# Reordered head schedule (V, Q and X steps), bias construction shared between GpSimd and Vector, and weight and bias prefetch across the head boundary

A Trainium2 kernel in raw Bass, reviewed for correctness before it was run.

## The reference

~~~python
import numpy as np
import jax
import jax.numpy as jnp
def _softmax(x, axis=-1):
    return jax.nn.softmax(x, axis=axis)
def _gelu(x):
    return jax.nn.gelu(x, approximate=True)
def _silu(x):
    return jax.nn.silu(x)
def _sigmoid(x):
    return jax.nn.sigmoid(x)
def _layernorm(x, axis=-1, eps=1e-05):
    m = jnp.mean(x, axis=axis, keepdims=True)
    v = jnp.var(x, axis=axis, keepdims=True)
    return (x - m) / jnp.sqrt(v + eps)
def _scatter_add(tgt, idx, src, axis=0):
    return tgt.at[idx].add(src)
def _segment_sum(src, seg, n):
    return jax.ops.segment_sum(src, seg, n)
kernel_name = 'mk_adj_resnorm_d1_adj_r2_0a16bd'
def setup_inputs(seed: int=0):
    np.random.seed(seed)
    _w = jnp.asarray
    def _rec_inputs():
        import jax
        import jax.numpy as jnp
        _gk = jax.random.key(seed)
        x = -0.000929 + 1 * jax.random.normal(jax.random.fold_in(_gk, 1), (2048, 256), jnp.float32)
        _w = (1.0 + jnp.arange(2048, dtype=jnp.float32)) ** (-0.5)
        _w = _w / _w.mean()
        _pij = jnp.clip(0.000976562 * _w[:, None] * _w[None, :], 0.0, 1.0)
        _a = jax.random.uniform(jax.random.fold_in(_gk, 2), (2048, 2048)) < _pij
        _af = _a.astype(jnp.float32)
        _af = _af * jax.random.uniform(jax.random.fold_in(_gk, 3), (2048, 2048), jnp.float32, 0.05, 5.22011)
        adj = _af
        return (x, adj)
    x, adj = _rec_inputs()
    def _L0_gnn_setup():
        import jax, jax.numpy as jnp
        import numpy as np
        N = 1024
        HID = 256
        H = 8
        key = jax.random.key(seed)
        ks = jax.random.split(key, 8)
        x = jax.random.normal(ks[0], (N, HID), dtype=jnp.float32)
        sp = jax.random.normal(ks[1], (N, N), dtype=jnp.float32)
        zero_mask = jax.random.uniform(ks[2], (N, N)) < 0.2
        spatial_encoding = jnp.where(zero_mask, 0.0, sp)
        edge_encoding = jax.random.normal(ks[3], (N, N), dtype=jnp.float32)
        s = 1.0 / np.sqrt(HID)
        Wq = jax.random.normal(ks[4], (HID, HID * H), dtype=jnp.float32) * s
        Wk = jax.random.normal(ks[5], (HID, HID * H), dtype=jnp.float32) * s
        Wv = jax.random.normal(ks[6], (HID, HID * H), dtype=jnp.float32) * s
        Wout = jax.random.normal(ks[7], (HID * H, HID), dtype=jnp.float32) * (1.0 / np.sqrt(HID * H))
        return {'x': x, 'spatial_encoding': spatial_encoding, 'edge_encoding': edge_encoding, 'Wq': Wq, 'Wk': Wk, 'Wv': Wv, 'Wout': Wout}
    _L0_gnn_all = _L0_gnn_setup()
    _L0_gnn_in = {k: v for k, v in _L0_gnn_all.items() if k in ('Wq', 'Wk', 'Wv', 'Wout')}
    del _L0_gnn_all
    return {'x': x, 'adj': adj, 'L0_gnn_Wq': _L0_gnn_in['Wq'], 'L0_gnn_Wk': _L0_gnn_in['Wk'], 'L0_gnn_Wv': _L0_gnn_in['Wv'], 'L0_gnn_Wout': _L0_gnn_in['Wout']}
def reference(x, adj, L0_gnn_Wq, L0_gnn_Wk, L0_gnn_Wv, L0_gnn_Wout):
    import jax
    import jax.numpy as jnp
    def _L0_gnn_ref(x, spatial_encoding, edge_encoding, Wq, Wk, Wv, Wout):
        import jax, jax.numpy as jnp
        import numpy as np
        N = 1024
        HID = 256
        H = 8
        n, d = x.shape
        h = Wq.shape[1] // d
        scale = d ** (-0.5)
        q = (x @ Wq).reshape(h, n, d)
        k = (x @ Wk).reshape(h, n, d)
        v = (x @ Wv).reshape(h, n, d)
        a = jnp.einsum('hnd,hmd->hnm', q, k) * scale
        a = a + spatial_encoding + edge_encoding
        mask = spatial_encoding == 0.0
        a = jnp.where(mask, -1000000.0, a)
        a = jax.nn.softmax(a, axis=-1)
        a = jnp.where(mask, 0.0, a)
        out = jnp.einsum('hnm,hmd->hnd', a, v)
        out = out.transpose(1, 0, 2).reshape(n, h * d)
        return out @ Wout
    x = _layernorm(x + _L0_gnn_ref(x, adj, adj, L0_gnn_Wq, L0_gnn_Wk, L0_gnn_Wv, L0_gnn_Wout), axis=-1)
    return x
_drawn_inputs = setup_inputs
def setup_inputs(seed=0):
    import zlib
    import numpy as np
    out = dict(_drawn_inputs(seed))
    spreads = {}
    factors = {}
    for name, (base, spread) in spreads.items():
        noise = np.random.default_rng([zlib.crc32(name.encode()), seed]).standard_normal(out[name].shape)
        drawn = base * np.exp(spread * noise) if base else spread * noise
        out[name] = jnp.asarray(drawn.astype(out[name].dtype))
    for name, factor in factors.items():
        out[name] = (out[name] * factor).astype(out[name].dtype)
    return out
~~~

## The kernel before

This version passed the check below.

~~~python
from contextlib import ExitStack
import numpy as np
import concourse.bass as bass
from concourse import mybir
ALU = mybir.AluOpType
ACT = mybir.ActivationFunctionType
AX = mybir.AxisListType
F32 = mybir.dt.float32
F32R = mybir.dt.float32r
P = 128
HIDDEN = 256
HEADS = 8
N = 2048
ROWS = N // HEADS
BLOCKS = N // ROWS
KC = HIDDEN // P
TILES = N // P
GROUP = 4
GROUPS = TILES // GROUP
GN = GROUP * P
BANK = 512
CHUNKS = N // BANK
HALF = N // 2
HJ = HALF // BLOCKS
EPS = 1e-5
MASKED = -1.0e6
BIG = -(2.0 ** 100)
NONE = -1.0e38
Q_SCALE = HIDDEN ** -0.5 / 2
UNITS = ([("v", c) for c in range(BLOCKS)] + [("q", c) for c in range(2, BLOCKS)]
         + [("k", c) for c in range(BLOCKS)] + [("q", c) for c in range(2)])
NU = len(UNITS)
AHEAD = list(range(NU - BLOCKS - 2, NU))
RING = 6
RAW = 3
SPLIT = 2
BIAS = 4
PT = 3
MASKS = 2
def schedule():
    steps = []
    for g in range(GROUPS):
        units = iter(range(BLOCKS))
        for i in range(GROUP):
            for m in range(CHUNKS):
                steps.append(("score", g, i, m))
                if g == 0 and m % 2:
                    steps.append(("unit", next(units)))
        if g == 0:
            steps.append(("wout",))
        if g < GROUPS - 1:
            steps += [("unit", BLOCKS + 2 * g), ("unit", BLOCKS + 2 * g + 1)]
        else:
            steps += [("x", kc) for kc in range(KC)]
        if g:
            steps += [("out", g - 1, b) for b in range(2)]
        ahead = iter(AHEAD if g == GROUPS - 1 else [])
        steps += [("turn", g, j) for j in range(PT - 1)]
        for j in range(TILES):
            if j + PT - 1 < TILES:
                steps.append(("turn", g, j + PT - 1))
            steps.append(("weigh", g, j))
            if j % 2 and j < TILES:
                steps += [("unit", k) for k in [next(ahead, None)] if k is not None]
        steps += [("unit", k) for k in ahead]
    return steps + [("out", GROUPS - 1, b) for b in range(2)]
HEAD = schedule()
START = [("x", kc) for kc in range(KC)] + [("unit", k) for k in AHEAD]
HANDED = ("score", "unit", "x", "out", "turn")
HALVED = ("unit", "x", "turn")
def numbers(steps, kinds):
    return {s: n for n, s in enumerate([s for s in steps if s[0] in kinds])}
BANK_NO, START_BANK_NO = numbers(HEAD, HANDED), numbers(START, HANDED)
HI_NO, START_HI_NO = numbers(HEAD, HALVED), numbers(START, HALVED)
BANKS, START_BANKS = len(BANK_NO), len(START_BANK_NO)
HIS, START_HIS = len(HI_NO), len(START_HI_NO)
START_UNITS = len(AHEAD)
assert BANKS % RING == 0 and START_BANKS % RING == 0 and NU % RAW == 0 and NU % SPLIT == 0
def build(nc, x, adj, wq, wk, wv, wout, out):
    adj_rows = adj.rearrange("(s p c) m -> c s p m", p=P, c=BLOCKS)
    x_rows = x.rearrange("(s p c) d -> c p s d", p=P, c=BLOCKS)
    out_rows = out.rearrange("(s p c) d -> c p s d", p=P, c=BLOCKS)
    weights = {"q": wq, "k": wk, "v": wv}
    bias_kept = nc.dram_tensor("bias_kept", (TILES, P, N), F32, kind="Internal").ap()
    with ExitStack() as ctx:
        def sb(name, shape, dt=F32):
            return ctx.enter_context(nc.sbuf_tensor(name, shape, dt))
        def sem(name):
            return ctx.enter_context(nc.semaphore(name))
        kt = sb("kt", [P, 2, KC, N], F32R)
        vv = sb("vv", [P, 2, TILES, HIDDEN], F32R)
        qt = sb("qt", [P, 2, KC, GN], F32R)
        xt = sb("xt", [P, 2, KC, ROWS], F32R)
        pt = sb("pt", [P, PT, 2, GN], F32R)
        ot = sb("ot", [P, 2, KC, GN], F32R)
        w_split = sb("w_split", [P, SPLIT, 2, KC, HIDDEN], F32R)
        wout_split = sb("wout_split", [P, 2, KC, HIDDEN], F32R)
        w_raw = sb("w_raw", [P, RAW, KC, HIDDEN])
        wout_raw = sb("wout_raw", [P, KC, HIDDEN])
        x_raw = sb("x_raw", [P, ROWS // P, HIDDEN])
        bias = sb("bias", [P, BIAS, N])
        mask = sb("mask", [P, MASKS, HALF])
        probs = sb("probs", [P, GROUP, N])
        y = sb("y", [P, TILES, HIDDEN])
        ident = sb("ident", [P, P])
        maxima = sb("maxima", [P, CHUNKS])
        top = sb("top", [P, 1])
        shift = sb("shift", [P, GROUP])
        masked_sum = sb("masked_sum", [P, TILES, 2])
        unmasked = sb("unmasked", [P, 1])
        floor = sb("floor", [P, TILES])
        masked = sb("masked", [P, TILES])
        exp_sum = sb("exp_sum", [P, GROUP])
        masked_arg = sb("masked_arg", [P, GROUP])
        masked_exp = sb("masked_exp", [P, GROUP])
        masked_part = sb("masked_part", [P, GROUP])
        denom = sb("denom", [P, GROUP])
        inv_denom = sb("inv_denom", [P, GROUP])
        stats = sb("stats", [P, TILES, 6])
        moments = sb("moments", [P, TILES, 2])
        var_eps = sb("var_eps", [P, TILES])
        std = sb("std", [P, TILES])
        inv_std = sb("inv_std", [P, TILES])
        ring = ctx.enter_context(nc.psum_tensor("ring", [P, RING, BANK], F32))
        ot_acc = ctx.enter_context(nc.psum_tensor("ot_acc", [P, KC, BANK], F32))
        y_loaded = sem("y_loaded")
        x_loaded = sem("x_loaded")
        wout_loaded = sem("wout_loaded")
        wout_hi_ready = sem("wout_hi_ready")
        wout_ready = sem("wout_ready")
        w_loaded = [sem(f"w_loaded{s}") for s in range(RAW)]
        w_hi_ready = sem("w_hi_ready")
        w_ready = sem("w_ready")
        adj_loaded = [sem(f"adj_loaded{s}") for s in range(4)]
        mask_ready = sem("mask_ready")
        mask_counted = sem("mask_counted")
        bias_ready = sem("bias_ready")
        bias_stored = [sem(f"bias_stored{s}") for s in range(2)]
        bias_loaded = [sem(f"bias_loaded{s}") for s in range(BIAS)]
        bias_used = sem("bias_used")
        ident_ready = sem("ident_ready")
        bank_full = sem("bank_full")
        bank_free = sem("bank_free")
        hi_ready = sem("hi_ready")
        shift_ready = sem("shift_ready")
        exp_ready = sem("exp_ready")
        masked_arg_ready = sem("masked_arg_ready")
        masked_exp_ready = sem("masked_exp_ready")
        ot_full = sem("ot_full")
        ot_hi_ready = sem("ot_hi_ready")
        ot_ready = sem("ot_ready")
        step = sem("step")
        first_step = sem("first_step")
        pool_step = sem("pool_step")
        dve_gate = sem("dve_gate")
        var_ready = sem("var_ready")
        std_ready = sem("std_ready")
        out_ready = sem("out_ready")
        stored = sem("stored")
        def bank_no(h, s):
            return START_BANK_NO[s] + 1 if h is None else h * BANKS + (START_BANKS + BANK_NO[s] + 1)
        def hi_no(h, s):
            return START_HI_NO[s] + 1 if h is None else h * HIS + (START_HIS + HI_NO[s] + 1)
        def unit_no(h, k):
            return AHEAD.index(k) + 1 if h is None else h * NU + (START_UNITS + k + 1)
        def unit_slot(h, k, slots):
            return (AHEAD.index(k) if h is None else START_UNITS + k) % slots
        def unit_loads(h, k):
            n = AHEAD.index(k) if h is None else START_UNITS + k
            return (n // RAW + 1) * 16 if h is None else h * (NU // RAW * 16) + (n // RAW + 1) * 16
        def bank_of(h, s):
            return ring[:, (START_BANK_NO if h is None else BANK_NO)[s] % RING, :]
        def two(ap):
            return ap.rearrange("p (a b) -> p a b", a=2)
        def split_of(h, s):
            if s[0] == "x":
                return [xt[:, part, s[1], :] for part in range(2)], bank_of(h, s)[:, 0:ROWS], 1.0
            if s[0] == "turn":
                return [pt[:, s[2] % PT, part, :] for part in range(2)], bank_of(h, s), 1.0
            kind, c = UNITS[s[1]]
            if kind == "k":
                dst = [kt[:, part, :, c * ROWS:(c + 1) * ROWS] for part in range(2)]
            elif kind == "v":
                dst = [vv[:, part, 2 * c:2 * c + 2, :] for part in range(2)]
            else:
                dst = [qt[:, part, :, c % 2 * ROWS:(c % 2 + 1) * ROWS] for part in range(2)]
            return dst, two(bank_of(h, s)), Q_SCALE if kind == "q" else 1.0
        def tile_ends(s):
            return s[0] == "score" and s[3] == CHUNKS - 1
        def bias_slot(first, t):
            return bias[:, t % 2 if first else t % BIAS, :]
        def adj_slot(k):
            return bias[:, 2 + k % 4 // 2, k % 2 * HALF:(k % 2 + 1) * HALF]
        block = ctx.enter_context(nc.Block())
        @block.sync
        def _(sp):
            def load_x(first_row):
                sp.dma_start(x_raw[:, :, :], x[bass.ds(first_row, ROWS), :].rearrange(
                    "(s p) d -> p s d", p=P)).then_inc(x_loaded, 16)
            def load_unit(h, k):
                kind, c = UNITS[k]
                sp.wait_ge(w_ready, unit_no(h, k))
                sp.dma_start(w_raw[:, unit_slot(h, k, RAW), :, :], weights[kind].rearrange(
                    "(k p) n -> p k n", p=P)[:, :, c * HIDDEN:(c + 1) * HIDDEN]
                             ).then_inc(w_loaded[unit_slot(h, k, RAW)], 16)
            def load_adj(k):
                if k >= 4:
                    sp.wait_ge(bias_ready, k - 3)
                sp.dma_start(adj_slot(k), adj_rows[k // 4, k // 2 % 2, :, k % 2 * HALF:(k % 2 + 1) * HALF]
                             ).then_inc(adj_loaded[k % 4], 16)
            def store_bias(t):
                sp.wait_ge(bias_ready, 2 * t + 2)
                sp.dma_start(bias_kept[t], bias_slot(True, t)).then_inc(bias_stored[t % 2], 16)
            def load_bias(h, t):
                sp.wait_ge(bias_used, h * TILES + t + 1)
                sp.dma_start(bias_slot(False, t), bias_kept[t]).then_inc(bias_loaded[t % BIAS], 16)
            def head(h, first):
                if not first:
                    for t in range(BIAS):
                        load_bias(h, t)
                sp.wait_ge(bank_full, h * BANKS + START_BANKS)
                load_x(((h + 1) % HEADS) * ROWS)
                sp.wait_ge(wout_ready, h + 1)
                sp.dma_start(wout_raw[:, :, :], wout[bass.ds(h * HIDDEN, HIDDEN), :].rearrange(
                    "(k p) n -> p k n", p=P)).then_inc(wout_loaded, 16)
                for k in range(RAW + SPLIT):
                    load_unit(h, k)
                for s in HEAD:
                    if s[0] == "unit" and s[1] + RAW + SPLIT < NU:
                        load_unit(h, s[1] + RAW + SPLIT)
                    if tile_ends(s):
                        t = GROUP * s[1] + s[2]
                        if first:
                            store_bias(t)
                            if t + 2 < TILES:
                                load_adj(2 * t + 4)
                                load_adj(2 * t + 5)
                        elif t + BIAS < TILES:
                            load_bias(h, t + BIAS)
            load_x(0)
            for n, k in enumerate(AHEAD):
                load_unit(None, k)
                if n in (2, 3, 4, 5):
                    load_adj(n - 2)
            for c in range(BLOCKS):
                sp.dma_start(y[:, 2 * c:2 * c + 2, :], x_rows[c]).then_inc(y_loaded, 16)
            head(0, True)
            for s in range(2):
                sp.wait_ge(bias_stored[s], 16 * (TILES // 2))
            sp.wait_ge(bias_used, BIAS + TILES)
            with sp.Fori(1, HEADS) as h:
                head(h, False)
            for c in range(BLOCKS):
                sp.wait_ge(out_ready, c + 1)
                sp.dma_start(out_rows[c], y[:, 2 * c:2 * c + 2, :]).then_inc(stored, 16)
            sp.wait_ge(stored, 16 * BLOCKS)
        @block.gpsimd
        def _(pool):
            def lo_unit(h, k):
                s, r = unit_slot(h, k, SPLIT), unit_slot(h, k, RAW)
                pool.wait_ge(w_hi_ready, unit_no(h, k))
                nc.gpsimd.tensor_tensor(w_split[:, s, 1, :, :], w_raw[:, r, :, :],
                                        w_split[:, s, 0, :, :].bitcast(F32), ALU.subtract).then_inc(w_ready, 1)
            def add_bias(t):
                for k in (2 * t, 2 * t + 1):
                    pool.wait_ge(mask_counted, k + 1)
                    if t >= 2 and k % 2 == 0:
                        pool.wait_ge(bias_used, BIAS + t - 1)
                        pool.wait_ge(bias_stored[t % 2], 16 * (t // 2))
                    dst = bias_slot(True, t).rearrange("p (c i) -> p c i", c=BLOCKS)
                    nc.gpsimd.tensor_tensor(
                        dst[:, :, k % 2 * HJ:(k % 2 + 1) * HJ],
                        adj_slot(k).rearrange("p (i c) -> p c i", c=BLOCKS),
                        mask[:, k % MASKS, :].rearrange("p (i c) -> p c i", c=BLOCKS),
                        ALU.add).then_inc(bias_ready, 1)
            def head(h, first):
                for k in range(SPLIT):
                    lo_unit(h, k)
                for s in HEAD:
                    if s[0] == "unit" and s[1] + SPLIT < NU:
                        lo_unit(h, s[1] + SPLIT)
                    elif s[0] == "wout":
                        pool.wait_ge(wout_hi_ready, h + 1)
                        nc.gpsimd.tensor_tensor(wout_split[:, 1, :, :], wout_raw[:, :, :],
                                                wout_split[:, 0, :, :].bitcast(F32), ALU.subtract
                                                ).then_inc(wout_ready, 1)
                    elif first and tile_ends(s) and GROUP * s[1] + s[2] + 2 < TILES:
                        add_bias(GROUP * s[1] + s[2] + 2)
            nc.gpsimd.memset(ident[:, :], 0.0).then_inc(pool_step, 1)
            pool.wait_ge(pool_step, 1)
            nc.gpsimd.affine_select(out=ident[:, :], in_=ident[:, :], compare_op=ALU.not_equal, fill=1.0, base=0,
                                    pattern=[[-1, P]], channel_multiplier=1).then_inc(ident_ready, 1)
            pool.sem_inc(w_ready, RAW)
            pool.sem_inc(wout_ready, 1)
            for n, k in enumerate(AHEAD):
                lo_unit(None, k)
                if n in (4, 8):
                    add_bias(n // 4 - 1)
            head(0, True)
            with pool.Fori(1, HEADS) as h:
                head(h, False)
        @block.scalar
        def _(act):
            def hi_unit(h, k):
                s, r = unit_slot(h, k, SPLIT), unit_slot(h, k, RAW)
                act.wait_ge(w_loaded[r], unit_loads(h, k))
                nc.scalar.activation(w_split[:, s, 0, :, :], w_raw[:, r, :, :], ACT.Copy).then_inc(w_hi_ready, 1)
            def hi_part(h, s):
                dst, src, factor = split_of(h, s)
                act.wait_ge(bank_full, bank_no(h, s))
                nc.scalar.activation(dst[0], src, ACT.Copy, scale=factor).then_inc(hi_ready, 1)
            def count(t):
                for k in (2 * t, 2 * t + 1):
                    act.wait_ge(mask_ready, k + 1)
                    nc.scalar.activation(mask[:, k % MASKS, :], mask[:, k % MASKS, :], ACT.Copy,
                                         accum_out=masked_sum[:, t, k % 2:k % 2 + 1]).then_inc(mask_counted, 1)
            def head(h, first):
                for k in range(SPLIT):
                    hi_unit(h, k)
                for s in HEAD:
                    if s[0] in HALVED:
                        hi_part(h, s)
                    if s[0] == "unit" and s[1] + SPLIT < NU:
                        hi_unit(h, s[1] + SPLIT)
                    elif s[0] == "wout":
                        act.wait_ge(wout_loaded, h * 16 + 16)
                        nc.scalar.activation(wout_split[:, 0, :, :], wout_raw[:, :, :], ACT.Copy
                                             ).then_inc(wout_hi_ready, 1)
                    elif tile_ends(s):
                        g, i = s[1], s[2]
                        t = GROUP * g + i
                        if first and t + 2 < TILES:
                            count(t + 2)
                        act.wait_ge(shift_ready, h * TILES + t + 1)
                        nc.scalar.activation(probs[:, i, :], probs[:, i, :], ACT.Exp, bias=shift[:, i:i + 1],
                                             scale=2.0, accum_out=exp_sum[:, i:i + 1]).then_inc(exp_ready, 1)
                        if i == GROUP - 1:
                            act.wait_ge(masked_arg_ready, h * GROUPS + g + 1)
                            nc.scalar.activation(masked_exp[:, :], masked_arg[:, :], ACT.Exp
                                                 ).then_inc(masked_exp_ready, 1)
                    elif s[0] == "weigh" and s[2] == TILES - 1:
                        for dc in range(KC):
                            act.wait_ge(ot_full, h * (GROUPS * KC) + s[1] * KC + dc + 1)
                            nc.scalar.activation(ot[:, 0, dc, :], ot_acc[:, dc, :], ACT.Copy
                                                 ).then_inc(ot_hi_ready, 1)
            for k in AHEAD[:SPLIT]:
                hi_unit(None, k)
            for n, s in enumerate(START):
                hi_part(None, s)
                if s[0] == "unit" and s[1] + SPLIT < NU:
                    hi_unit(None, s[1] + SPLIT)
                if n in (3, 6):
                    count(n // 3 - 1)
            head(0, True)
            with act.Fori(1, HEADS) as h:
                head(h, False)
            act.wait_ge(var_ready, 1)
            nc.scalar.activation(std[:, :], var_eps[:, :], ACT.Sqrt).then_inc(std_ready, 1)
        @block.tensor
        def _(pe):
            def product(dst, lhs, rhs, first, last):
                nc.tensor.matmul(dst, lhs(1), rhs(0), start=first, stop=False)
                nc.tensor.matmul(dst, lhs(0), rhs(1), start=False, stop=False)
                return nc.tensor.matmul(dst, lhs(0), rhs(0), start=False, stop=last)
            def turn_x(bank, kc):
                for n in range(ROWS // P):
                    last = nc.tensor.transpose(bank[:, n * P:(n + 1) * P], x_raw[:, n, kc * P:(kc + 1) * P],
                                               ident[:, :])
                return last
            def project(h, bank, k):
                pe.wait_ge(w_ready, unit_no(h, k) + RAW)
                w = w_split[:, unit_slot(h, k, SPLIT)]
                for b in range(2):
                    cut = slice(b * P, (b + 1) * P)
                    for kc in range(KC):
                        def of_x(part, cols=slice(0, ROWS)):
                            return xt[:, part, kc, cols]
                        def of_w(part, cols=slice(0, HIDDEN)):
                            return w[:, part, kc, cols]
                        if UNITS[k][0] == "v":
                            last = product(two(bank)[:, b, :], lambda n: of_x(n, cut), of_w, kc == 0, kc == KC - 1)
                        else:
                            last = product(two(bank)[:, b, :], lambda n: of_w(n, cut), of_x, kc == 0, kc == KC - 1)
                return last
            def score(h, first, bank, g, i, m):
                if i == m == 0:
                    if g:
                        pe.wait_ge(bank_free, bank_no(h, ("unit", BLOCKS + 2 * g - 1)) + RING)
                    else:
                        pe.wait_ge(bank_free, h * BANKS + (START_BANKS + RING - (0 if first else 2)))
                for dc in range(KC):
                    last = product(bank, lambda n: qt[:, n, dc, i * P:(i + 1) * P],
                                   lambda n: kt[:, n, dc, m * BANK:(m + 1) * BANK], dc == 0, dc == KC - 1)
                return last
            def out_product(h, bank, g, b):
                if b == 0:
                    pe.wait_ge(ot_ready, h * (GROUPS * KC) + (g + 1) * KC)
                    pe.wait_ge(wout_ready, h + 2)
                for n in range(2):
                    cut = slice((2 * b + n) * P, (2 * b + n + 1) * P)
                    for dc in range(KC):
                        last = product(two(bank)[:, n, :], lambda part: ot[:, part, dc, cut],
                                       lambda part: wout_split[:, part, dc, :], dc == 0, dc == KC - 1)
                return last
            def turn_probs(h, bank, g, j):
                for i in range(GROUP):
                    if j == 0:
                        pe.wait_ge(exp_ready, h * TILES + GROUP * g + i + 1)
                    last = nc.tensor.transpose(bank[:, i * P:(i + 1) * P], probs[:, i, j * P:(j + 1) * P],
                                               ident[:, :])
                return last
            def weigh(h, g, j):
                pe.wait_ge(bank_free, bank_no(h, ("turn", g, j)) + RING)
                for dc in range(KC):
                    last = product(ot_acc[:, dc, :], lambda n: vv[:, n, j, dc * P:(dc + 1) * P],
                                   lambda n: pt[:, j % PT, n, :], j == 0, j == TILES - 1)
                    if j == TILES - 1:
                        last.then_inc(ot_full, 1)
            def run(h, steps, first=True):
                for s in steps:
                    if s[0] in HANDED:
                        bank = bank_of(h, s)
                        pe.wait_ge(bank_free, bank_no(h, s))
                    if s[0] == "x":
                        if s[1] == 0:
                            pe.wait_ge(x_loaded, 16 if h is None else h * 16 + 32)
                        turn_x(bank, s[1]).then_inc(bank_full, 1)
                    elif s[0] == "unit":
                        if s[1] == AHEAD[0]:
                            pe.wait_ge(bank_free, bank_no(h, ("x", KC - 1)) + RING)
                        project(h, bank, s[1]).then_inc(bank_full, 1)
                    elif s[0] == "score":
                        score(h, first, bank, *s[1:]).then_inc(bank_full, 1)
                    elif s[0] == "out":
                        out_product(h, bank, *s[1:]).then_inc(bank_full, 1)
                    elif s[0] == "turn":
                        turn_probs(h, bank, *s[1:]).then_inc(bank_full, 1)
                    elif s[0] == "weigh":
                        weigh(h, *s[1:])
            pe.wait_ge(ident_ready, 1)
            run(None, START)
            run(0, HEAD)
            with pe.Fori(1, HEADS) as h:
                run(h, HEAD, False)
        @block.vector
        def _(dve):
            GROUP_STEPS = 3
            STEPS = GROUPS * GROUP_STEPS
            made = [0]
            def own(ins):
                made[0] += 1
                ins.then_inc(first_step, 1)
                dve.wait_ge(first_step, made[0])
            def lo_part(h, s):
                dst, src, factor = split_of(h, s)
                dve.wait_ge(hi_ready, hi_no(h, s))
                nc.vector.scalar_tensor_tensor(out=dst[1], in0=src, scalar=factor, in1=dst[0].bitcast(F32),
                                               op0=ALU.mult, op1=ALU.subtract).then_inc(bank_free, 1)
            def write_masks(t):
                for k in (2 * t, 2 * t + 1):
                    dve.wait_ge(adj_loaded[k % 4], (k // 4 + 1) * 16)
                    if k >= MASKS:
                        dve.wait_ge(bias_ready, k - MASKS + 1)
                    nc.vector.tensor_scalar(mask[:, k % MASKS, :], adj_slot(k), 0.0, BIG, ALU.is_equal, ALU.mult
                                            ).then_inc(mask_ready, 1)
            def find_floor(t):
                dve.wait_ge(mask_counted, 2 * t + 2)
                own(nc.vector.tensor_scalar(unmasked[:, :], masked_sum[:, t, 0:1], masked_sum[:, t, 1:2], 0.0,
                                            ALU.add, ALU.is_equal))
                own(nc.vector.tensor_scalar(floor[:, t:t + 1], unmasked[:, :], NONE, MASKED / 2, ALU.mult, ALU.min))
            def bias_scores(h, first, s):
                g, i, m = s[1:]
                t = GROUP * g + i
                if m == 0:
                    if first:
                        find_floor(t)
                        dve.wait_ge(bias_ready, 2 * t + 2)
                    else:
                        dve.wait_ge(bias_loaded[t % BIAS], h * (TILES // BIAS * 16)
                                    + (t // BIAS + 1 - TILES // BIAS) * 16)
                dve.wait_ge(bank_full, bank_no(h, s))
                dve.sem_inc(dve_gate, 1)
                cut = slice(m * BANK, (m + 1) * BANK)
                nc.vector.tensor_tensor_reduce(probs[:, i, cut], bank_of(h, s), bias_slot(first, t)[:, cut],
                                               1.0, floor[:, t:t + 1], ALU.add, ALU.max, maxima[:, m:m + 1]
                                               ).then_inc(bank_free, 1)
                if m < CHUNKS - 1:
                    return
                dve.wait_ge(bank_free, bank_no(h, s) + RING)
                nc.vector.tensor_reduce(top[:, :], maxima[:, :], AX.X, ALU.max).then_inc(bias_used, 1)
                dve.wait_ge(bias_used, h * TILES + (t + 1 + BIAS))
                nc.vector.tensor_scalar(shift[:, i:i + 1], top[:, :], -2.0, None, ALU.mult).then_inc(shift_ready, 1)
                if first and t + 2 < TILES:
                    write_masks(t + 2)
                if i == GROUP - 1:
                    dve.wait_ge(shift_ready, h * TILES + GROUP * (g + 1))
                    nc.vector.tensor_scalar(masked_arg[:, :], shift[:, :], MASKED, 0.0, ALU.add, ALU.min
                                            ).then_inc(masked_arg_ready, 1)
            def invert_denominators(h, first, g):
                tiles = slice(GROUP * g, GROUP * (g + 1))
                if first:
                    own(nc.vector.tensor_tensor(masked[:, tiles], masked_sum[:, tiles, 0], masked_sum[:, tiles, 1],
                                                ALU.add))
                    own(nc.vector.tensor_scalar(masked[:, tiles], masked[:, tiles], 1.0 / BIG, None, ALU.mult))
                dve.wait_ge(masked_exp_ready, h * GROUPS + g + 1)
                nc.vector.tensor_tensor(masked_part[:, :], masked[:, tiles], masked_exp[:, :], ALU.mult
                                        ).then_inc(step, 1)
                dve.wait_ge(step, h * STEPS + g * GROUP_STEPS + 1)
                dve.wait_ge(exp_ready, h * TILES + GROUP * (g + 1))
                nc.vector.tensor_tensor(denom[:, :], masked_part[:, :], exp_sum[:, :], ALU.add).then_inc(step, 1)
                dve.wait_ge(step, h * STEPS + g * GROUP_STEPS + 2)
                nc.vector.reciprocal(inv_denom[:, :], denom[:, :]).then_inc(step, 1)
            def add_output(h, s):
                g, b = s[1:]
                dve.wait_ge(step, h * STEPS + (g + 1) * GROUP_STEPS)
                dve.wait_ge(bank_full, bank_no(h, s))
                for n in range(2):
                    i = 2 * b + n
                    rows = y[:, GROUP * g + i, :]
                    last = nc.vector.scalar_tensor_tensor(
                        out=rows, in0=two(bank_of(h, s))[:, n, :], scalar=inv_denom[:, i:i + 1], in1=rows,
                        op0=ALU.mult, op1=ALU.add)
                last.then_inc(bank_free, 1)
            def split_output(h, g):
                for dc in range(KC):
                    dve.wait_ge(ot_hi_ready, h * (GROUPS * KC) + g * KC + dc + 1)
                    nc.vector.scalar_tensor_tensor(out=ot[:, 1, dc, :], in0=ot_acc[:, dc, :], scalar=1.0,
                                                   in1=ot[:, 0, dc, :].bitcast(F32), op0=ALU.mult,
                                                   op1=ALU.subtract).then_inc(ot_ready, 1)
            def head(h, first):
                for s in HEAD:
                    if s[0] in HALVED:
                        lo_part(h, s)
                    elif s[0] == "score":
                        bias_scores(h, first, s)
                    elif s[0] == "out":
                        add_output(h, s)
                    elif s[0] == "weigh" and s[2] == TILES - 1:
                        invert_denominators(h, first, s[1])
                        split_output(h, s[1])
            dve.sem_inc(bank_free, RING)
            dve.sem_inc(bias_used, BIAS)
            for n, s in enumerate(START):
                lo_part(None, s)
                if n in (2, 5):
                    write_masks(n // 3)
            dve.wait_ge(y_loaded, 16 * BLOCKS)
            head(0, True)
            with dve.Fori(1, HEADS) as h:
                head(h, False)
            done = HEADS * STEPS
            dve.wait_ge(bank_free, HEADS * BANKS + START_BANKS + RING)
            for t in range(TILES):
                nc.vector.bn_stats(stats[:, t, :], y[:, t, :]).then_inc(step, 1)
            for t in range(TILES):
                dve.wait_ge(step, done + t + 1)
                nc.vector.bn_aggr(moments[:, t, :], stats[:, t, :]).then_inc(step, 1)
            dve.wait_ge(step, done + 2 * TILES)
            nc.vector.tensor_scalar(var_eps[:, :], moments[:, :, 1], EPS, None, ALU.add).then_inc(var_ready, 1)
            dve.wait_ge(std_ready, 1)
            nc.vector.reciprocal(inv_std[:, :], std[:, :]).then_inc(step, 1)
            dve.wait_ge(step, done + 2 * TILES + 1)
            for t in range(TILES):
                last = nc.vector.tensor_scalar(y[:, t, :], y[:, t, :], moments[:, t, 0:1], inv_std[:, t:t + 1],
                                               ALU.subtract, ALU.mult)
                if t % 2:
                    last.then_inc(out_ready, 1)
def kernel(x, adj, L0_gnn_Wq, L0_gnn_Wk, L0_gnn_Wv, L0_gnn_Wout):
    import concourse.bacc as bacc
    from concourse.bass_utils import run_bass_kernel_spmd
    nc = bacc.Bacc("TRN2", target_bir_lowering=False, num_devices=1)
    arrays = {"x": x, "adj": adj, "wq": L0_gnn_Wq, "wk": L0_gnn_Wk, "wv": L0_gnn_Wv, "wout": L0_gnn_Wout}
    arrays = {name: np.ascontiguousarray(a) for name, a in arrays.items()}
    aps = [nc.dram_tensor(name, a.shape, mybir.dt.from_np(a.dtype), kind="ExternalInput").ap()
           for name, a in arrays.items()]
    out = nc.dram_tensor("out", (N, HIDDEN), F32, kind="ExternalOutput").ap()
    build(nc, *aps, out)
    return run_bass_kernel_spmd(nc, [arrays], core_ids=[0]).results[0]["out"]
~~~

## The change

The change removes stalls between score groups and between heads. Two V projections and the output products are placed around the first transposes of a group, the next head's X transposes move to the end of group 2, and the first K projections directly follow the last scores. Half of the first-head bias work moves from GpSimd to Vector, with one ready semaphore per producer. The sync queue now issues the next head's bias and weight loads behind the last scores of the current head.

~~~diff
--- before.py
+++ after.py
@@ -26,10 +26,10 @@
 MASKED = -1.0e6
 BIG = -(2.0 ** 100)
 NONE = -1.0e38
 Q_SCALE = HIDDEN ** -0.5 / 2
-UNITS = ([("v", c) for c in range(BLOCKS)] + [("q", c) for c in range(2, BLOCKS)]
-         + [("k", c) for c in range(BLOCKS)] + [("q", c) for c in range(2)])
+UNITS = ([("v", c) for c in range(6)] + [("q", 2), ("q", 3)] + [("v", c) for c in range(6, BLOCKS)]
+         + [("q", c) for c in range(4, BLOCKS)] + [("k", c) for c in range(BLOCKS)] + [("q", 0), ("q", 1)])
 NU = len(UNITS)
 AHEAD = list(range(NU - BLOCKS - 2, NU))
 RING = 6
 RAW = 3
@@ -37,34 +37,30 @@
 BIAS = 4
 PT = 3
 MASKS = 2
 def schedule():
+    units = iter(range(NU))
+    def unit():
+        return ("unit", next(units))
     steps = []
     for g in range(GROUPS):
-        units = iter(range(BLOCKS))
         for i in range(GROUP):
             for m in range(CHUNKS):
                 steps.append(("score", g, i, m))
-                if g == 0 and m % 2:
-                    steps.append(("unit", next(units)))
-        if g == 0:
-            steps.append(("wout",))
-        if g < GROUPS - 1:
-            steps += [("unit", BLOCKS + 2 * g), ("unit", BLOCKS + 2 * g + 1)]
-        else:
+                if g == 0 and m % 2 and (i, m) < (GROUP - 1, 0):
+                    steps.append(unit())
+        steps += [("wout",)] if g == 0 else []
+        steps += [unit(), unit()]
+        steps += [("out", g - 1, 0) if g else unit(), ("turn", g, 0)]
+        steps += [("out", g - 1, 1) if g else unit(), ("turn", g, 1)]
+        for j in range(TILES):
+            steps += [("turn", g, j + PT - 1)] if j + PT - 1 < TILES else []
+            steps.append(("weigh", g, j))
+            if g == GROUPS - 1 and j % 2 and j < 12:
+                steps.append(unit())
+        if g == GROUPS - 2:
             steps += [("x", kc) for kc in range(KC)]
-        if g:
-            steps += [("out", g - 1, b) for b in range(2)]
-        ahead = iter(AHEAD if g == GROUPS - 1 else [])
-        steps += [("turn", g, j) for j in range(PT - 1)]
-        for j in range(TILES):
-            if j + PT - 1 < TILES:
-                steps.append(("turn", g, j + PT - 1))
-            steps.append(("weigh", g, j))
-            if j % 2 and j < TILES:
-                steps += [("unit", k) for k in [next(ahead, None)] if k is not None]
-        steps += [("unit", k) for k in ahead]
-    return steps + [("out", GROUPS - 1, b) for b in range(2)]
+    return steps + [("unit", k) for k in units] + [("out", GROUPS - 1, b) for b in range(2)]
 HEAD = schedule()
 START = [("x", kc) for kc in range(KC)] + [("unit", k) for k in AHEAD]
 HANDED = ("score", "unit", "x", "out", "turn")
 HALVED = ("unit", "x", "turn")
@@ -133,9 +129,9 @@
         w_ready = sem("w_ready")
         adj_loaded = [sem(f"adj_loaded{s}") for s in range(4)]
         mask_ready = sem("mask_ready")
         mask_counted = sem("mask_counted")
-        bias_ready = sem("bias_ready")
+        bias_ready = {"pool": sem("bias_ready_pool"), "dve": sem("bias_ready_dve")}
         bias_stored = [sem(f"bias_stored{s}") for s in range(2)]
         bias_loaded = [sem(f"bias_loaded{s}") for s in range(BIAS)]
         bias_used = sem("bias_used")
         ident_ready = sem("ident_ready")
@@ -190,8 +186,23 @@
         def bias_slot(first, t):
             return bias[:, t % 2 if first else t % BIAS, :]
         def adj_slot(k):
             return bias[:, 2 + k % 4 // 2, k % 2 * HALF:(k % 2 + 1) * HALF]
+        def maker(k):
+            return "dve" if k % 2 or k < 4 else "pool"
+        def wait_for_bias(eng, k):
+            eng.wait_ge(bias_ready[maker(k)], sum(maker(n) == maker(k) for n in range(k + 1)))
+        def add_bias(eng, k):
+            t = k // 2
+            eng.wait_ge(mask_counted, k + 1)
+            if t >= 2:
+                eng.wait_ge(bias_used, BIAS + t - 1)
+                eng.wait_ge(bias_stored[t % 2], 16 * (t // 2))
+            dst = bias_slot(True, t).rearrange("p (c i) -> p c i", c=BLOCKS)
+            eng.tensor_tensor(dst[:, :, k % 2 * HJ:(k % 2 + 1) * HJ],
+                              adj_slot(k).rearrange("p (i c) -> p c i", c=BLOCKS),
+                              mask[:, k % MASKS, :].rearrange("p (i c) -> p c i", c=BLOCKS),
+                              ALU.add).then_inc(bias_ready[maker(k)], 1)
         block = ctx.enter_context(nc.Block())
         @block.sync
         def _(sp):
             def load_x(first_row):
@@ -204,53 +215,66 @@
                     "(k p) n -> p k n", p=P)[:, :, c * HIDDEN:(c + 1) * HIDDEN]
                              ).then_inc(w_loaded[unit_slot(h, k, RAW)], 16)
             def load_adj(k):
                 if k >= 4:
-                    sp.wait_ge(bias_ready, k - 3)
+                    wait_for_bias(sp, k - 4)
                 sp.dma_start(adj_slot(k), adj_rows[k // 4, k // 2 % 2, :, k % 2 * HALF:(k % 2 + 1) * HALF]
                              ).then_inc(adj_loaded[k % 4], 16)
             def store_bias(t):
-                sp.wait_ge(bias_ready, 2 * t + 2)
+                for k in (2 * t, 2 * t + 1):
+                    wait_for_bias(sp, k)
                 sp.dma_start(bias_kept[t], bias_slot(True, t)).then_inc(bias_stored[t % 2], 16)
             def load_bias(h, t):
                 sp.wait_ge(bias_used, h * TILES + t + 1)
                 sp.dma_start(bias_slot(False, t), bias_kept[t]).then_inc(bias_loaded[t % BIAS], 16)
-            def head(h, first):
-                if not first:
-                    for t in range(BIAS):
-                        load_bias(h, t)
+            def begin(h):
                 sp.wait_ge(bank_full, h * BANKS + START_BANKS)
                 load_x(((h + 1) % HEADS) * ROWS)
                 sp.wait_ge(wout_ready, h + 1)
                 sp.dma_start(wout_raw[:, :, :], wout[bass.ds(h * HIDDEN, HIDDEN), :].rearrange(
                     "(k p) n -> p k n", p=P)).then_inc(wout_loaded, 16)
-                for k in range(RAW + SPLIT):
-                    load_unit(h, k)
-                for s in HEAD:
-                    if s[0] == "unit" and s[1] + RAW + SPLIT < NU:
-                        load_unit(h, s[1] + RAW + SPLIT)
-                    if tile_ends(s):
-                        t = GROUP * s[1] + s[2]
-                        if first:
-                            store_bias(t)
-                            if t + 2 < TILES:
-                                load_adj(2 * t + 4)
-                                load_adj(2 * t + 5)
-                        elif t + BIAS < TILES:
-                            load_bias(h, t + BIAS)
+            def feed(h, s, first=False):
+                if s[0] == "unit" and s[1] + RAW + SPLIT < NU:
+                    load_unit(h, s[1] + RAW + SPLIT)
+                if tile_ends(s):
+                    t = GROUP * s[1] + s[2]
+                    if first:
+                        store_bias(t)
+                        if t + 2 < TILES:
+                            load_adj(2 * t + 4)
+                            load_adj(2 * t + 5)
+                    elif t + BIAS < TILES:
+                        load_bias(h, t + BIAS)
+            last_scores = HEAD.index(("score", GROUPS - 1, GROUP - 1, CHUNKS - 1))
+            before, behind = HEAD[:last_scores + 1], HEAD[last_scores + 1:]
             load_x(0)
             for n, k in enumerate(AHEAD):
                 load_unit(None, k)
-                if n in (2, 3, 4, 5):
-                    load_adj(n - 2)
+                if n in (1, 2, 3, 4):
+                    load_adj(n - 1)
             for c in range(BLOCKS):
                 sp.dma_start(y[:, 2 * c:2 * c + 2, :], x_rows[c]).then_inc(y_loaded, 16)
-            head(0, True)
+            for k in range(RAW + SPLIT):
+                load_unit(0, k)
+            begin(0)
+            for s in before:
+                feed(0, s, True)
             for s in range(2):
                 sp.wait_ge(bias_stored[s], 16 * (TILES // 2))
             sp.wait_ge(bias_used, BIAS + TILES)
             with sp.Fori(1, HEADS) as h:
-                head(h, False)
+                coming = iter(range(BIAS))
+                for s in behind:
+                    feed(h - 1, s)
+                    if s[0] == "turn" and s[2] < BIAS:
+                        load_bias(h, next(coming))
+                for k in range(RAW + SPLIT):
+                    load_unit(h, k)
+                begin(h)
+                for s in before:
+                    feed(h, s)
+            for s in behind:
+                feed(HEADS - 1, s)
             for c in range(BLOCKS):
                 sp.wait_ge(out_ready, c + 1)
                 sp.dma_start(out_rows[c], y[:, 2 * c:2 * c + 2, :]).then_inc(stored, 16)
             sp.wait_ge(stored, 16 * BLOCKS)
@@ -260,20 +284,8 @@
                 s, r = unit_slot(h, k, SPLIT), unit_slot(h, k, RAW)
                 pool.wait_ge(w_hi_ready, unit_no(h, k))
                 nc.gpsimd.tensor_tensor(w_split[:, s, 1, :, :], w_raw[:, r, :, :],
                                         w_split[:, s, 0, :, :].bitcast(F32), ALU.subtract).then_inc(w_ready, 1)
-            def add_bias(t):
-                for k in (2 * t, 2 * t + 1):
-                    pool.wait_ge(mask_counted, k + 1)
-                    if t >= 2 and k % 2 == 0:
-                        pool.wait_ge(bias_used, BIAS + t - 1)
-                        pool.wait_ge(bias_stored[t % 2], 16 * (t // 2))
-                    dst = bias_slot(True, t).rearrange("p (c i) -> p c i", c=BLOCKS)
-                    nc.gpsimd.tensor_tensor(
-                        dst[:, :, k % 2 * HJ:(k % 2 + 1) * HJ],
-                        adj_slot(k).rearrange("p (i c) -> p c i", c=BLOCKS),
-                        mask[:, k % MASKS, :].rearrange("p (i c) -> p c i", c=BLOCKS),
-                        ALU.add).then_inc(bias_ready, 1)
             def head(h, first):
                 for k in range(SPLIT):
                     lo_unit(h, k)
                 for s in HEAD:
@@ -284,19 +296,17 @@
                         nc.gpsimd.tensor_tensor(wout_split[:, 1, :, :], wout_raw[:, :, :],
                                                 wout_split[:, 0, :, :].bitcast(F32), ALU.subtract
                                                 ).then_inc(wout_ready, 1)
                     elif first and tile_ends(s) and GROUP * s[1] + s[2] + 2 < TILES:
-                        add_bias(GROUP * s[1] + s[2] + 2)
+                        add_bias(nc.gpsimd, 2 * (GROUP * s[1] + s[2]) + 4)
             nc.gpsimd.memset(ident[:, :], 0.0).then_inc(pool_step, 1)
             pool.wait_ge(pool_step, 1)
             nc.gpsimd.affine_select(out=ident[:, :], in_=ident[:, :], compare_op=ALU.not_equal, fill=1.0, base=0,
                                     pattern=[[-1, P]], channel_multiplier=1).then_inc(ident_ready, 1)
             pool.sem_inc(w_ready, RAW)
             pool.sem_inc(wout_ready, 1)
-            for n, k in enumerate(AHEAD):
+            for k in AHEAD:
                 lo_unit(None, k)
-                if n in (4, 8):
-                    add_bias(n // 4 - 1)
             head(0, True)
             with pool.Fori(1, HEADS) as h:
                 head(h, False)
         @block.scalar
@@ -348,9 +358,9 @@
             for n, s in enumerate(START):
                 hi_part(None, s)
                 if s[0] == "unit" and s[1] + SPLIT < NU:
                     hi_unit(None, s[1] + SPLIT)
-                if n in (3, 6):
+                if n in (4, 7):
                     count(n // 3 - 1)
             head(0, True)
             with act.Fori(1, HEADS) as h:
                 head(h, False)
@@ -384,9 +394,9 @@
                 return last
             def score(h, first, bank, g, i, m):
                 if i == m == 0:
                     if g:
-                        pe.wait_ge(bank_free, bank_no(h, ("unit", BLOCKS + 2 * g - 1)) + RING)
+                        pe.wait_ge(bank_free, bank_no(h, ("unit", UNITS.index(("q", 2 * g + 1)))) + RING)
                     else:
                         pe.wait_ge(bank_free, h * BANKS + (START_BANKS + RING - (0 if first else 2)))
                 for dc in range(KC):
                     last = product(bank, lambda n: qt[:, n, dc, i * P:(i + 1) * P],
@@ -459,9 +469,9 @@
             def write_masks(t):
                 for k in (2 * t, 2 * t + 1):
                     dve.wait_ge(adj_loaded[k % 4], (k // 4 + 1) * 16)
                     if k >= MASKS:
-                        dve.wait_ge(bias_ready, k - MASKS + 1)
+                        wait_for_bias(dve, k - MASKS)
                     nc.vector.tensor_scalar(mask[:, k % MASKS, :], adj_slot(k), 0.0, BIG, ALU.is_equal, ALU.mult
                                             ).then_inc(mask_ready, 1)
             def find_floor(t):
                 dve.wait_ge(mask_counted, 2 * t + 2)
@@ -473,9 +483,10 @@
                 t = GROUP * g + i
                 if m == 0:
                     if first:
                         find_floor(t)
-                        dve.wait_ge(bias_ready, 2 * t + 2)
+                        for k in (2 * t, 2 * t + 1):
+                            wait_for_bias(dve, k)
                     else:
                         dve.wait_ge(bias_loaded[t % BIAS], h * (TILES // BIAS * 16)
                                     + (t // BIAS + 1 - TILES // BIAS) * 16)
                 dve.wait_ge(bank_full, bank_no(h, s))
@@ -483,8 +494,10 @@
                 cut = slice(m * BANK, (m + 1) * BANK)
                 nc.vector.tensor_tensor_reduce(probs[:, i, cut], bank_of(h, s), bias_slot(first, t)[:, cut],
                                                1.0, floor[:, t:t + 1], ALU.add, ALU.max, maxima[:, m:m + 1]
                                                ).then_inc(bank_free, 1)
+                if first and m == 1 and 2 <= t + 1 < TILES:
+                    add_bias(nc.vector, 2 * t + 3)
                 if m < CHUNKS - 1:
                     return
                 dve.wait_ge(bank_free, bank_no(h, s) + RING)
                 nc.vector.tensor_reduce(top[:, :], maxima[:, :], AX.X, ALU.max).then_inc(bias_used, 1)
@@ -541,10 +554,13 @@
             dve.sem_inc(bank_free, RING)
             dve.sem_inc(bias_used, BIAS)
             for n, s in enumerate(START):
                 lo_part(None, s)
-                if n in (2, 5):
-                    write_masks(n // 3)
+                if n in (3, 6):
+                    write_masks(n // 3 - 1)
+                if n in (5, 8):
+                    for k in (0, 1):
+                        add_bias(nc.vector, n // 3 * 2 - 2 + k)
             dve.wait_ge(y_loaded, 16 * BLOCKS)
             head(0, True)
             with dve.Fori(1, HEADS) as h:
                 head(h, False)
~~~

## The check

The check is the build for the chip, then a run in the instruction-level simulator with its race detector on. The run must end, and the outputs must be finite and agree with the reference within bounds. The ways it can end:

A. it passes
B. a data race: two accesses to the same memory (SBUF, PSUM or DRAM) that nothing orders, a PSUM bank conflict among them
C. a semaphore race: a wait that different increments can meet, or an increment or clear that is not ordered with a wait and can change what the wait sees
D. deadlock or hang: instructions wait on each other for ever, whether the build finds the cycle, the simulator stops, or the run times out
E. NaN or inf turns up in an output or on the way
F. wrong values: finite, but they differ from the reference by more than the check allows
G. a read of memory that was never written or still holds another tile's data, or an access out of bounds
H. the build refuses the kernel: no space, an operand or instruction that the hardware rules do not allow, or a check of the builder such as low-precision accumulation
I. the chip stops the program with an error

## The review, before the run

**Schedule counts.** Units are drawn in order: 10 in group 0, 2 each in groups 1 and 2, 8 in group 3, then 22 and 23. That is all 24. HANDED is 64+24+2+8+64 = 162 = 27·6 and START is 12, so the ring phases still line up. The last two handed steps are still `out`, so the `- 2` in the first score wait of a later head still covers q0 and q1.

**Operand reuse.**
- `xt`: the last current-head reader is unit 13. The `x` steps follow it on PE, and ACT writes only after their `bank_full`. Unit 14 waits for the last `x` to be freed.
- `kt`: k0 is projected after every group 3 score.
- `qt`: `UNITS.index(("q", 2 * g + 1))` gives units 7, 11 and 13, which are the right waits.
- `vv`: v6 is freed before turn(0,0) and v7 before turn(0,1). `weigh(0,12)` and later waits are past both.
- `pt`, `ot`, `ot_acc`, `inv_denom`: each overwrite still follows its last reader through PE or DVE order.

**Bias producers.** DVE makes k = 0,1,2,3,5,…,31 (18 increments) and Pool makes 4,6,…,30 (14). Both run in increasing k, so the count in `wait_for_bias` names exactly half k. Each semaphore has one incrementing engine.

For tile t, both producers wait `BIAS + t - 1` (tiles 0..t-2 used) and `16 * (t // 2)` on `bias_stored`. The next store of that parity cannot start before both halves exist. At t=15 the wait is 112, meaning seven stores (tiles 1..13).

**Least trusted: Pool and DVE fill one bias slot with nothing ordering them.** Pool writes columns c·256+0..127 and DVE writes c·256+128..255. The byte sets are disjoint but their bounding ranges overlap.

The old version already had such a pattern. ACT writes `kt[:, 0, :, block c+1]` while DVE reads block c, unordered, with overlapping spans and disjoint bytes. It passed, so the detector evidently compares actual patterns.

**Masks and adj slots.** `write_masks(k)` waits for bias k-2, `load_adj(k)` waits for bias k-4, and `store_bias` waits for both halves. In START, DVE writes masks at n=3 and 6, ACT counts at n=4 and 7, and DVE adds at n=5 and 8. The adj loads are issued after sync's units 1..4, which need at most the second low split. No cycle.

**Deadlock in head 0.** At tile t, m=1, DVE needs count(t+1) and store(t-1).
- Count(t+1) needs `write_masks(t+1)`, which DVE issued at the end of tile t-1.
- Store(t-1) follows weight loads for earlier units. Their low splits wait on Pool's add issued at tile end t-2, which needs earlier counts and store(t-2).
- At the end of tile t, `write_masks(t+2)` needs Pool's half 2t+2, issued at tile end t-1, and DVE's own half, issued at m=1.

Every dependency points backwards.

**Sync across heads.** `before` triggers loads through unit 18 and `behind` loads 19..23.
- The head 0 wait `bias_used >= 20` needs only scores and earlier units.
- Turns 0..3 of group 3 give exactly four `load_bias(h, ...)`. For t=0, `h*16+1` means tile 12 of the previous head was used.
- The waits for all stores and for `bias_used >= 20` come before the first reload, so `bias_kept` and slots 0..3 are safe.
- `load_unit(h,4)` needs the low split of (h,1), available once ACT enters head h. `begin(h)` then waits for the final `out`. Neither blocks work of head h-1.
- The last `behind` after the loop supplies head 7.

**Wout and weights.** `wout_raw` is reloaded after the previous low split. The `wout_split` overwrite on ACT follows unit 5's `bank_full`, so the previous head's products are complete. `w_split` slot parity is unchanged.

**Operands and numerics.** The Vector add takes two SBUF fp32 inputs starting at partition 0, with two free dimensions, and no PSUM operand. The sum is adj plus 0 or 0 plus -2^100, the same as on Pool. No unwritten region becomes readable. `h - 1` in a semaphore value is new, but it is ordinary arithmetic of the kind already used on `h`.

A 86%, B 4%, C 2%, D 4%, E 0.5%, F 1.5%, G 0.5%, H 1.3%, I 0.2%.
Forecast: A

## The result

The version passed the check.

## An earlier try

An earlier version of this change failed with a data race:

~~~text
RaceCondition: Single-core race (core 0)
WRITE(mask) without proper synchronization with prior op READ(mask) which is DVE instruction #9, but this WRITE is only synchronized with DVE instructions through #6.
Prior Instruction I-5650 : DVE TensorTensor wait:S[mask_counted]>=1 out=[dt.float32@bias_set:[[8192, 128], [256, 8], [1, 128]]] in=[dt.float32@bias_set+4096:[[8192, 128], [1, 8], [8, 128]], dt.float32@mask_set:[[2048, 128], [1, 8], [8, 128]]] op=AluOpType.add  update:S[bias_ready_dve]++1
Current Instruction I-5656 : DVE TensorScalarPtr wait:S[adj_loaded2]>=16 out=[dt.float32@mask_set:[[2048, 128], [1, 1024]]] in=[dt.float32@bias_set+6144:[[8192, 128], [1, 1024]], 0, -1267650600228229400000000000000] op0=AluOpType.is_equal reverse0=False op1=AluOpType.mult reverse1=False apply_transpose=False is_tensor_scalar_addr=False is_scalar_tensor_tensor=False is_tensor_tensor_scan=False negate_second_output=False  update:S[mask_ready]++1
~~~

From that version to this one:

~~~diff
--- before.py
+++ after.py
@@ -189,9 +189,8 @@
             return bias[:, 2 + k % 4 // 2, k % 2 * HALF:(k % 2 + 1) * HALF]
         def maker(k):
             return "dve" if k % 2 or k < 4 else "pool"
-        def wait_for_bias(eng, k, own=None):
-            if maker(k) != own:
-                eng.wait_ge(bias_ready[maker(k)], sum(maker(n) == maker(k) for n in range(k + 1)))
+        def wait_for_bias(eng, k):
+            eng.wait_ge(bias_ready[maker(k)], sum(maker(n) == maker(k) for n in range(k + 1)))
         def add_bias(eng, k):
             t = k // 2
             eng.wait_ge(mask_counted, k + 1)
@@ -471,7 +470,7 @@
                 for k in (2 * t, 2 * t + 1):
                     dve.wait_ge(adj_loaded[k % 4], (k // 4 + 1) * 16)
                     if k >= MASKS:
-                        wait_for_bias(dve, k - MASKS, "dve")
+                        wait_for_bias(dve, k - MASKS)
                     nc.vector.tensor_scalar(mask[:, k % MASKS, :], adj_slot(k), 0.0, BIG, ALU.is_equal, ALU.mult
                                             ).then_inc(mask_ready, 1)
             def find_floor(t):
~~~

## Why

The shared mask buffer is the place the evidence decides. `mask` has two slots, `mask[:, k % MASKS, :]`. Vector writes one, ACT counts it in place, and then either Pool or Vector reads it in `add_bias`.

In the earlier try `write_masks` passed `"dve"` as `own`, and `if maker(k) != own` skipped the wait when Vector itself had made the half. The detector then reported `WRITE(mask) without proper synchronization with prior op READ(mask) which is DVE instruction #9`.

Counting the Vector stream in `START` places this. Four `lo_part`, two masks and two more `lo_part` make eight, so #9 is the add for k = 0. The reported write waits `S[adj_loaded2]>=16`, so it is the mask for k = 2, in the same slot.

Its ordering reached only #6, the mask for k = 1. That fits the add for k = 1, which waits for `mask_counted` 2, which ACT raises after `mask_ready` 2. Issue order on one engine did not count as completion.

This version waits in `wait_for_bias(dve, k - MASKS)` for every k from `MASKS` on, whichever engine made the half. For k = 2 that is `bias_ready["dve"]` at 1, which only the add for k = 0 can supply. The diff printed with the earlier try holds this one repair and no other, and the version passed.

**Counts with two producers.** `maker` gives Vector k = 0 to 3 and the odd k above, 18 halves. Pool gets k = 4, 6, up to 30, 14 halves. Each has its own semaphore and makes its halves in rising k, so `sum(maker(n) == maker(k) for n in range(k + 1))` names half k exactly. A single shared counter would let one engine's increment satisfy a wait meant for the other's half (not run).

**Bias slots.** A half for tile t overwrites what tile t-2 used. `eng.wait_ge(bias_used, BIAS + t - 1)` covers the reads: the `tensor_reduce` that raises `bias_used` first waits for `bank_free` of the last score. `eng.wait_ge(bias_stored[t % 2], 16 * (t // 2))` covers the store. Scores and `store_bias` wait for both halves. Pool and Vector write interleaved, disjoint columns of one slot with no wait between the two adds, and the detector accepted that.

**No cycle over Vector's own wait.** At the end of tile t, `write_masks(t + 2)` waits for halves 2t+2 and 2t+3. From t = 1, Vector issues 2t+3 at `m == 1` of the same tile, earlier in its code. Pool's 2t+2 is issued at the end of tile t-1 in Pool's order. It needs the count of tile t+1, and ACT places that count before it waits for tile t-1's shift. Vector writes those masks right after that shift.

**New step order.** The steps draw all 24 units. The handed steps stay at 162 = 27·6, so the `BANKS % RING` assertion holds. `UNITS.index(("q", 2 * g + 1))` gives 7, 11 and 13. The `x` steps follow unit 13, the last user of the old `xt`. Unit 14 overwrites `kt` only after group 3's scores.

**Across heads.** `load_bias(h, t)` waits for `bias_used` at h·16 + t + 1. With the initial 4, for t = 0 to 3 that is the end of tile 12 + t of head h-1, from h = 2 on the last user of slot t; before head 1, `sp.wait_ge(bias_used, BIAS + TILES)` covers all tiles of head 0. For t from 4 on it is the end of tile t - 4 of head h, and there a value one lower would allow a reload over data still being read (not run).

The evidence does not settle how much time the change saves, the numerical margin, or by what rule the detector accepts the interleaved writes. Apart from the `own` skip, no slip named here was run.

## On a chip

The simulator pass does not show that Pool's and Vector's halves really overlap. The Trainium skill's page on SBUF says a Vector instruction with two SBUF inputs and a GpSimd instruction that reads SBUF contend for the shared read interface, and the later one blocks; both adds are of that kind, so the split may gain less than planned. This rests on that skill page and the code, and concerns speed only.

## The review in hindsight

The forecast was right. The deciding steps were the per-producer count, "so the count in `wait_for_bias` names exactly half k", and the short line "`write_masks(k)` waits for bias k-2", which is the ordering the earlier try lacked.

The second line did not say why Vector must wait on its own earlier add. The place named as least trusted was Pool and Vector filling one bias slot, while the failure of the earlier try was Vector overwriting a mask its own add was still reading. The code shows this hazard: after the change, `add_bias(nc.vector, ...)` reads `mask[:, k % MASKS, :]`, and a later `tensor_scalar` on the same engine writes that slot.

The argument for the interleaved bias writes, drawn from the overlapping `kt` spans in the version that passed, was sound support from a run already known. The dependency order given for head 0 agrees with the code.

## What to carry to other kernels

When work moves from one engine to another, check again every buffer that the new engine also writes: a wait that used to cross engines can become a same-engine wait, and outside TensorE issue order alone is no reason to drop it. Here, leaving it out was reported as a race on a write after a read. The Trainium skill's page on VectorE likewise says that its drain does not make a same-engine read after write safe. When two engines take over one producer's role, give each its own semaphore and check that every wait value counts only that engine's increments.
